# A change to a kernel

A Trainium2 kernel in raw Bass. Each change is traced through the code before it is run; then its result is given, and at the end why.

## The inputs

From the reference program:

~~~python
kernel_name = 'mk_decoder_preln_d2_seqx_r8_85d0f6'
~~~

The reference program's inputs, by name, type and shape:

~~~text
x: float32 [4, 256, 256]
ctx_512: float32 [4, 256, 64]
mask_SxS2_bk1: bool [256, 256]
mask_BxS2_bf0: bool [4, 256]
L0_attn_Wq: float32 [3, 256, 256]
L0_attn_Wk: float32 [3, 256, 256]
L0_attn_Wv: float32 [3, 256, 256]
L0_attn_fc_w: float32 [256, 256]
L0_attn_fc_b: float32 [256]
L0_xattn_W_k: float32 [64, 64]
L0_xattn_b_k: float32 [64]
L0_xattn_ln_gamma: float32 [256]
L0_xattn_ln_beta: float32 [256]
L0_ffn_W_up: float32 [16, 448, 256]
L0_ffn_W_gate: float32 [16, 448, 256]
L0_ffn_W_down: float32 [16, 256, 448]
L0_ffn_gate_inp: float32 [16, 256]
L1_attn_Wq: float32 [256, 256]
L1_attn_Wk: float32 [256, 256]
L1_attn_Wv: float32 [256, 256]
L1_attn_Wb: float32 [256, 16]
L1_attn_bb: float32 [16]
L1_attn_Wo: float32 [256, 256]
L1_xattn_Wq: float32 [64, 64]
L1_xattn_bq: float32 [64]
L1_xattn_Wk: float32 [64, 64]
L1_xattn_bk: float32 [64]
L1_ffn_gate_w: float32 [256, 64]
L1_ffn_gate_proj: float32 [64, 256, 96]
L1_ffn_up_proj: float32 [64, 256, 96]
L1_ffn_down_proj: float32 [64, 96, 256]
~~~

## The kernel

This version passes the check below. Parts that the changes do not touch are left out, as marked.

~~~python
from contextlib import ExitStack
import numpy as np
import concourse.bass as bass
from concourse import mybir
F32 = mybir.dt.float32
F32R = mybir.dt.float32r
BF16 = mybir.dt.bfloat16
F16 = mybir.dt.float16
I32 = mybir.dt.int32
U8 = mybir.dt.uint8
ALU = mybir.AluOpType
ACT = mybir.ActivationFunctionType
AX = mybir.AxisListType
P = 128
B, S, C = 4, 256, 256
TOKENS = B * S
TILES = TOKENS // P
TPB = S // P
KC = C // P
DC = 64
# ... lines 21 to 51 left out
def rsqrt(dve, link, out, v, t):
    link(dve.tensor_scalar(t.bitcast(I32), v.bitcast(I32), 1, None, ALU.logical_shift_right))
    link(dve.tensor_scalar(out.bitcast(I32), t.bitcast(I32), -1.0, float(0x5F3759DF), ALU.mult, ALU.add))
    for _ in range(3):
        link(dve.scalar_tensor_tensor(out=t, in0=out, scalar=-0.5, in1=out, op0=ALU.mult, op1=ALU.mult))
        link(dve.tensor_tensor(t, t, v, ALU.mult))
        link(dve.scalar_tensor_tensor(out=out, in0=t, scalar=1.5, in1=out, op0=ALU.add, op1=ALU.mult))
def split_matmul(pe, out, stationary, moving, start, stop):
    for n, (a, b) in enumerate(PASSES):
        last = pe.matmul(out, stationary[a], moving[b], start=start and n == 0, stop=stop and n == 2,
                         skip_group_check=True)
    return last
def prologue(nc, k, io, norm):
    sem = lambda name: stage_semaphore(nc, k, name)
    with ExitStack() as own:
        tmp = lambda name, shape, dt: own.enter_context(nc.sbuf_tensor(name, shape, dt))
        ctx_t = tmp("ctx_t", [DC + 1, TOKENS], F32)
        wkv = tmp("wkv", [DC + 1, DC], F32)
        wqx = tmp("wqx", [DC + 1, DC], F32)
        wkx = tmp("wkx", [DC + 1, DC], F32)
# ... lines 72 to 83 left out
        with nc.Block() as block:
            @block.sync
            def _(sp):
                sp.dma_start(ctx_t[0:DC, :], io["ctx_t"]).then_inc(loaded_ctx, 16)
                for tile, w, bias in ((wkv, io["x0_wt"], io["x0_b"]), (wqx, io["x1_wqt"], io["x1_bq"]),
                                      (wkx, io["x1_wkt"], io["x1_bk"])):
                    sp.dma_start(tile[0:DC, :], w).then_inc(loaded_ctx, 16)
                    sp.dma_start(tile[DC:DC + 1, :], bias.rearrange("(a n) -> a n", a=1)).then_inc(loaded_ctx, 16)
# ... lines 92 to 103 left out
            def _(pe):
                pe.wait_ge(loaded_ctx, 16 * 7)
                pe.wait_ge(ones_set, 1)
                for n, (kind, i) in enumerate(jobs):
# ... lines 108 to 116 left out
                    if kind in (KVT, QX, KX):
                        w = {KVT: wkv, QX: wqx, KX: wkx}[kind]
                        last = pe.matmul(bank[0:DC, :], w[:], ctx_t[:, i * 512:(i + 1) * 512], start=True, stop=True)
                    elif kind == KV:
                        for t in range(TILES):
                            last = pe.matmul(bank[:, t * DC:(t + 1) * DC], ctx_t[:, t * P:(t + 1) * P], wkv[:],
# ... lines 123 to 135 left out
            def _(act):
                for n, (kind, i) in enumerate(jobs):
                    bank = k.ps[:, n % 8, :]
                    act.wait_ge(product, n + 1)
                    if kind in (KVT, QX, KX):
                        out = {KVT: k.kv_t, QX: q_x, KX: k_x}[kind]
                        act.activation(out[:, i * 512:(i + 1) * 512], bank[0:DC, :], ACT.Copy).then_inc(high_out, 1)
                    elif kind == KV:
                        act.activation(k.kv[:].rearrange("p t d -> p (t d)"), bank, ACT.Copy).then_inc(high_out, 1)
# ... lines 145 to 152 left out
            def _(dve):
                dve.memset(k.one[:], 1.0)
                dve.memset(ctx_t[DC:DC + 1, :], 1.0).then_inc(ones_set, 1)
# ... lines 156 to 167 left out
def norm_tensors(nc, k, scope, whole=True):
    k.norms += 1
    k.xn = scope.enter_context(nc.sbuf_tensor(f"xn_{k.norms}", [P, TILES, C], F32))
    k.xt = [scope.enter_context(nc.sbuf_tensor(f"xt{s}_{k.norms}", [P, KC, TOKENS], F32R)) for s in range(2)]
    k.xt_whole = scope.enter_context(nc.sbuf_tensor(f"xt_whole_{k.norms}", [P, KC, TOKENS], F32)) if whole else None
class LayerNorm:
    def __init__(self, nc, k, name):
        sem = lambda what: stage_semaphore(nc, k, f"{name}_{what}")
        self.k = k
        self.stats, self.step, self.normed = sem("stats"), sem("step"), sem("normed")
        self.turned, self.high_out, self.low_out = sem("turned"), sem("high"), sem("low")
    def normalise(self, dve, arrivals=None):
# ... lines 180 to 182 left out
        for i in range(TILES):
            if arrivals is not None and i % TPB == 0:
                dve.wait_ge(arrivals[i // TPB], 16)
# ... lines 186 to 190 left out
        link(dve.tensor_scalar(k.ln_v[:], mv[:, :, 1], LN_EPS, None, ALU.add))
# ... lines 192 to 195 left out
    def split_low(self, dve):
        k, high_out, low_out = self.k, self.high_out, self.low_out
        for i in range(TILES):
            dve.wait_ge(high_out, i + 1)
            dve.tensor_tensor(k.xt[1][:, :, i * P:(i + 1) * P],
                              k.ps[:, i % 4, 0:KC * P].rearrange("p (a c) -> p a c", a=KC),
                              k.xt[0][:, :, i * P:(i + 1) * P].bitcast(F32), ALU.subtract).then_inc(low_out, 1)
    def turn(self, pe, split=True):
        k, normed, turned = self.k, self.normed, self.turned
        for i in range(TILES):
            pe.wait_ge(normed, i + 1)
            if i >= 4:
                pe.wait_ge(self.low_out if split else self.high_out, i - 3)
            for c in range(KC):
                last = pe.transpose(k.ps[:, i % 4, c * P:(c + 1) * P], k.xn[:, i, c * P:(c + 1) * P], k.ident[:])
            last.then_inc(turned, 1)
    def copy_out(self, act, split=True):
        k, turned, high_out = self.k, self.turned, self.high_out
        to = k.xt[0] if split else k.xt_whole
        for i in range(TILES):
            act.wait_ge(turned, i + 1)
            act.activation(to[:, :, i * P:(i + 1) * P],
                           k.ps[:, i % 4, 0:KC * P].rearrange("p (a c) -> p a c", a=KC), ACT.Copy)\
               .then_inc(high_out, 1)
class Router:
    def __init__(self, nc, k, name, weights, experts):
        self.k, self.weights, self.experts = k, weights, experts
    def multiply(self, pe, norm):
        k, gate_w = self.k, self.weights.gate_w
        pe.wait_ge(self.weights.gate_in, 16)
        for t in range(TILES):
            pe.wait_ge(norm.high_out, t + 1)
            for c in range(KC):
                last = pe.matmul(k.ps[:, 6, t * self.experts:(t + 1) * self.experts],
                                 k.xt_whole[:, c, t * P:(t + 1) * P], gate_w[:, c, :], start=c == 0, stop=c == KC - 1,
                                 skip_group_check=True)
        last.then_inc(self.weights.routed, 1)
def layernorm(nc, k, name, fetch=None, prepare=None, convert=None, router=None, arrivals=None, split=True, finish=None):
    norm = LayerNorm(nc, k, name)
    if router is not None:
        router = Router(nc, k, name, *router)
    with nc.Block() as block:
        @block.sync
        def _(sp):
            if fetch is not None:
                fetch(sp, norm)
        @block.gpsimd
        def _(pool):
            if prepare is not None:
                prepare(pool, norm)
        @block.vector
        def _(dve):
            norm.normalise(dve, arrivals)
            if split:
                norm.split_low(dve)
        if split or router is not None:
            @block.tensor
            def _(pe):
                norm.turn(pe, split)
                if router is not None:
                    router.multiply(pe, norm)
        @block.scalar
        def _(act):
            if convert is not None:
                convert(act)
            if split or router is not None:
                norm.copy_out(act, split)
            if finish is not None:
                finish(act, norm)
def attention0(nc, k, io):
    sem = lambda what: stage_semaphore(nc, k, f"a0_{what}")
    with ExitStack() as own:
        tmp = lambda name, shape, dt: own.enter_context(nc.sbuf_tensor(name, shape, dt))
        y = [[tmp(f"a0_y{h}{s}", [P, KC, TOKENS], F32R) for s in range(2)] for h in range(AH)]
        e32 = tmp("a0_e32", [P, 2, TPB, S], F32)
        e = [tmp(f"a0_e{s}", [P, 2, TPB, S], F32R) for s in range(2)]
        v32 = tmp("a0_v32", [P, 2, TPB, C], F32)
        v = [tmp(f"a0_v{s}", [P, 2, TPB, C], F32R) for s in range(2)]
        nmax = tmp("a0_nmax", [P, 2, TPB], F32)
        den = tmp("a0_den", [P, 2, TPB], F32)
        rden = tmp("a0_rden", [P, 2, TPB], F32)
        fcb = tmp("a0_fcb", [P, C], F32)
        y_product, y_high, y_low = sem("y_product"), sem("y_high"), sem("y_low")
        bias_in, biased = sem("bias_in"), sem("biased")
        scored, maxed, exped, e_high, e_low = sem("scored"), sem("maxed"), sem("exped"), sem("e_high"), sem("e_low")
        valued, v_done, summed, added, step = sem("valued"), sem("v_done"), sem("summed"), sem("added"), sem("step")
        y_jobs = [(h, m, half) for h in range(AH) for m in range(KC) for half in range(2)]
        its = [(b, h) for b in range(B) for h in range(AH)]
        with nc.Block() as block:
            @block.sync
            def _(sp):
                sp.dma_start(fcb[:], io["a0_fcb"].rearrange("(a n) -> a n", a=1).broadcast_to([P, C])).then_inc(bias_in, 16)
            @block.gpsimd
            def _(pool):
                pool.wait_ge(bias_in, 16)
                for t in range(TILES):
                    last = pool.tensor_tensor(k.x[:, t, :], k.x[:, t, :], fcb[:], ALU.add)
                last.then_inc(biased, 1)
            @block.tensor
            def _(pe):
                for n, (h, m, half) in enumerate(y_jobs):
                    if n >= 4:
                        pe.wait_ge(y_low, n - 3)
                    for c in range(KC):
                        last = split_matmul(pe, k.ps[:, n % 4, :],
                                            [t[:, h, c, m * P:(m + 1) * P] for t in k.m_],
                                            [t[:, c, half * 512:(half + 1) * 512] for t in k.xt],
# ... lines 303 to 319 left out
                for n, (b, h) in enumerate(its):
                    if n >= 2:
                        pe.wait_ge(exped, n - 1)
                    for m in range(TPB):
                        for c in range(KC):
                            tok = b * S + m * P
                            last = split_matmul(pe, k.ps[:, 4 + n % 2, m * S:(m + 1) * S],
                                                [t[:, c, tok:tok + P] for t in k.xt],
# ... lines 328 to 332 left out
                    for m in range(TPB):
                        for c in range(KC):
                            tok = b * S + m * P
                            last = split_matmul(pe, k.ps[:, 6 + n % 2, m * C:(m + 1) * C],
                                                [t[:, c, tok:tok + P] for t in k.xt],
# ... lines 338 to 364 left out
            def _(dve):
# ... lines 366 to 371 left out
                def add(b):
# ... lines 373 to 376 left out
                    dve.tensor_tensor(xb, k.ps[:, b % 2, :].rearrange("p (t c) -> p t c", t=TPB), xb, ALU.add)\
                       .then_inc(added, 1)
                def maxima(n):
                    dve.wait_ge(scored, n + 1)
                    if n >= 2:
                        dve.wait_ge(exped, n - 1)
                    dve.tensor_reduce(nmax[:, n % 2, :], k.ps[:, 4 + n % 2, :].rearrange("p (t c) -> p t c", t=TPB),
                                      AX.X, ALU.max, negate=True).then_inc(maxed, 1)
                maxima(0)
                for n, (b, h) in enumerate(its):
                    if n + 1 < len(its):
                        maxima(n + 1)
                    dve.wait_ge(exped, n + 1)
                    link(dve.reciprocal(rden[:, n % 2, :], den[:, n % 2, :]))
                    dve.wait_ge(valued, n + 1)
                    for m in range(TPB):
                        last = dve.tensor_scalar(v32[:, n % 2, m, :], k.ps[:, 6 + n % 2, m * C:(m + 1) * C],
                                                 rden[:, n % 2, m:m + 1], 1.0 / AH, ALU.mult, ALU.mult)
                    link(last)
                    if n >= 2:
                        dve.wait_ge(summed, n - 1)
                    link(dve.tensor_copy(v[0][:, n % 2, :, :], v32[:, n % 2, :, :]))
                    dve.tensor_tensor(v[1][:, n % 2, :, :], v32[:, n % 2, :, :], v[0][:, n % 2, :, :].bitcast(F32),
                                      ALU.subtract).then_inc(v_done, 1)
                    dve.wait_ge(e_high, n + 1)
                    dve.tensor_tensor(e[1][:, n % 2, :, :], e32[:, n % 2, :, :], e[0][:, n % 2, :, :].bitcast(F32),
                                      ALU.subtract).then_inc(e_low, 1)
                    if h == 1 and b >= 1:
                        add(b - 1)
                add(B - 1)
def cross0(nc, k, io, weights):
    sem = lambda what: stage_semaphore(nc, k, f"x0_{what}")
# ... lines 409 to 415 stand in the diff
        beta = tmp("x0_beta", [P, S], F32)
# ... lines 417 to 423 stand in the diff
        scale = float(C) ** -0.5
        with nc.Block() as block:
            @block.sync
            def _(sp):
                for tile, row in ((gamma, io["x0_gamma"]), (beta, io["x0_beta"])):
                    sp.dma_start(tile[:], row.rearrange("(a n) -> a n", a=1).broadcast_to([P, S])).then_inc(loaded, 16)
                weights.fetch_first(sp)
                sp.wait_ge(scores_out, B)
                sp.dma_start(k.scores_x, scores_x[:]).then_inc(k.scores_x_out, 16)
                sp.wait_ge(k.scores_x_out, 16)
            @block.gpsimd
            def _(pool):
                weights.prepare(pool)
# ... lines 437 to 445 stand in the diff
                    pe.wait_ge(mid_out, b + 1)
                    for t in range(TPB):
                        tok = b * S + t * P
                        last = pe.matmul(k.ps[:, 4 + b, t * S:(t + 1) * S], mid[:, tok:tok + P],
                                         k.kv_t[:, b * S:(b + 1) * S], start=True, stop=True)
                    last.then_inc(sim_product, 1)
                for b in range(B):
                    for t in range(TPB):
                        tok = b * S + t * P
                        last = pe.matmul(k.ps[:, b, t * S:(t + 1) * S], k.q_x[:, tok:tok + P],
                                         k.k_x[:, b * S:(b + 1) * S], start=True, stop=True)
                    last.then_inc(scores_product, 1)
            @block.scalar
            def _(act):
                for b in range(B):
                    act.wait_ge(mid_product, b + 1)
                    act.activation(mid[:, b * S:(b + 1) * S], k.ps[0:DC, b, 0:S], ACT.Copy, scale=scale)\
                       .then_inc(mid_out, 1)
                for b in range(B):
                    act.wait_ge(scores_product, b + 1)
                    act.activation(scores_x[:, b * TPB:(b + 1) * TPB, :].rearrange("p t s -> p (t s)"), k.ps[:, b, :],
                                   ACT.Copy, scale=float(DC) ** -0.5).then_inc(scores_out, 1)
                for t in range(TILES):
                    act.wait_ge(ready, t + 1)
                    act.activation(sim[:, t, :], sim[:, t, :], ACT.Exp, bias=nmax[:, t:t + 1],
                                   accum_out=den[:, t:t + 1]).then_inc(exped, 1)
# ... lines 472 to 481 stand in the diff
                    dve.bn_stats(k.ln_stats[:, t, :], k.ps[:, 4 + t // TPB, (t % TPB) * S:(t % TPB + 1) * S])\
                       .then_inc(stats, 1)
                for t in range(TILES):
                    dve.wait_ge(stats, t + 1)
                    last = dve.bn_aggr(k.ln_mv[:, t, :], k.ln_stats[:, t, :])
                link(last)
                link(dve.tensor_scalar(k.ln_v[:], k.ln_mv[:, :, 1], 1e-6, None, ALU.add))
                rsqrt(dve, link, k.ln_rstd[:], k.ln_v[:], k.ln_t[:])
                dve.wait_ge(loaded, 32)
                for t in range(TILES):
                    dve.scalar_tensor_tensor(out=sim[:, t, :], in0=k.ps[:, 4 + t // TPB, (t % TPB) * S:(t % TPB + 1) * S],
                                             scalar=k.ln_mv[:, t, 0:1], in1=gamma[:], op0=ALU.subtract, op1=ALU.mult)\
                        .then_inc(scaled, 1)
                for t in range(TILES):
                    dve.wait_ge(scaled, t + 1)
                    link(dve.scalar_tensor_tensor(out=sim[:, t, :], in0=sim[:, t, :], scalar=k.ln_rstd[:, t:t + 1],
                                                  in1=beta[:], op0=ALU.mult, op1=ALU.add))
                    dve.tensor_reduce(nmax[:, t:t + 1], sim[:, t, :], AX.X, ALU.max, negate=True).then_inc(ready, 1)
                for t in range(TILES):
                    dve.wait_ge(exped, t + 1)
                    link(dve.reciprocal(rden[:, t:t + 1], den[:, t:t + 1]))
                    dve.scalar_tensor_tensor(out=k.x[:, t, :], in0=sim[:, t, :], scalar=rden[:, t:t + 1],
                                             in1=k.x[:, t, :], op0=ALU.mult, op1=ALU.add).then_inc(added, 1)
                dve.wait_ge(added, TILES)
def top_weights(dve, link, k, logits, r, chosen, width, top, wait_exp, signal_exp):
    for t in range(TILES):
        last = dve.max(r.top8[:, t, :], logits[:, t, 0:width])
    link(last)
    link(dve.tensor_tensor(r.e[:], logits[:, :, 0:width],
                           r.top8[:, :, 0:1].broadcast_to([P, TILES, width]), ALU.subtract))
# ... lines 512 to 516 left out
        last = dve.match_replace(chosen[:, t, :], r.top8[:, t, :], logits[:, t, :], -r.least)
# ... lines 518 to 523 left out
    link(dve.tensor_reduce(r.sum[:], r.w[:], AX.X, ALU.add))
# ... lines 525 to 530 left out
HALF = TOKENS // 2
SLOTS = P
BLOCKS0 = (TOKENS * TOP0 - E0) // SLOTS + E0
# ... lines 534 to 542 left out
class Experts0Tables:
    def __init__(self, nc, k, io, own):
        sem = lambda what: stage_semaphore(nc, k, f"e0_{what}")
        tmp = lambda name, shape, dt: own.enter_context(nc.sbuf_tensor(f"e0_{name}", shape, dt))
        self.k, self.gate = k, io["e0_router"]
        self.gate_w = tmp("gate_w", [P, KC, E0], F32)
        self.before = tmp("before", [P, P], BF16)
# ... lines 550 to 562 left out
        self.rows = nc.dram_tensor("e0_rows", (TOKENS + SLOTS, ROW), F32, kind="Internal").ap()
        self.total = nc.dram_tensor("e0_total", (TOKENS + SLOTS, C), F32, kind="Internal").ap()
# ... lines 565 to 567 left out
    def fetch_first(self, sp):
        sp.dma_start(self.gate_w[:], self.gate.rearrange("(k p) e -> p k e", p=P)).then_inc(self.gate_in, 16)
        sp.wait_ge(self.tail_set, 1)
        for e in range(W0RING):
            self.fetch(sp, e)
    def fetch(self, sp, e):
        pair, j, ring = e // 2, e % 2, e % W0RING
        weights_in = self.weights_in[ring]
        for m in range(2):
            whole = self.sources[m][pair].rearrange("p (k n) -> p k n", k=KC)
            to = self.w[:, ring, m * KC * H0:(m + 1) * KC * H0].rearrange("p (k n) -> p k n", k=KC)
            full, rest = H0T * P * j, 2 * H0T * P + H0R * j
            sp.dma_start(to[:, :, 0:H0T * P], whole[:, :, full:full + H0T * P]).then_inc(weights_in, 16)
            sp.dma_start(to[:, :, H0T * P:H0], whole[:, :, rest:rest + H0R]).then_inc(weights_in, 16)
# ... lines 582 to 584 left out
    def prepare(self, pool):
# ... lines 586 to 601 left out
        pool.iota(self.lane_spare[:], [[0, 1]], base=TOKENS, channel_multiplier=1,
# ... lines 603 to 608 left out
        pool.iota(self.tokens[:, :, 0], [[P, TILES]], base=-TOKENS, channel_multiplier=1,
                  allow_small_or_imprecise_dtypes=True).then_inc(const_set, 1)
    def write_rows(self, sp, norm):
        k = self.k
        sp.wait_ge(self.const_set, 14)
        sp.dma_start(self.rows[TOKENS:TOKENS + SLOTS, :], self.zero[:]).then_inc(self.rows_out, 16)
        sp.dma_start(self.total[TOKENS:TOKENS + SLOTS, :], self.zero[:, 0:C]).then_inc(self.total_out, 16)
        sp.dma_start(self.total[0:TOKENS, :].rearrange("(t p) c -> p t c", p=P), k.x[:]).then_inc(self.total_out, 16)
        sp.wait_ge(norm.normed, TILES)
        sp.dma_start(self.rows[0:TOKENS, 0:C].rearrange("(t p) c -> p t c", p=P), k.xn[:]).then_inc(self.rows_out, 16)
        sp.wait_ge(self.rows_out, 16 * 2)
        sp.wait_ge(self.total_out, 16 * 2)
def experts0(nc, k, io, tables):
    sem = lambda what: stage_semaphore(nc, k, f"e0_{what}")
    with ExitStack() as own:
        tmp = lambda name, shape, dt: own.enter_context(nc.sbuf_tensor(f"e0_{name}", shape, dt))
# ... lines 625 to 661 left out
        turned, xt_out, up_product, silu_done, h_done = (sem("turned"), sem("xt_out"), sem("up_product"),
# ... lines 663 to 665 left out
        with nc.Block() as block:
            @block.sync
            def _(sp):
                sp.wait_ge(w_ready, 1)
                sp.dma_start(tables.rows[0:TOKENS, C:ROW].rearrange("(t p) c -> p t c", p=P), wt[:])\
# ... lines 671 to 676 left out
                for e in range(W0RING, E0):
                    freed = sp.value_load(last_block[0:1, e - W0RING:e - W0RING + 1], min_val=1, max_val=BLOCKS0)
                    sp.wait_ge(down_done, freed)
                    tables.fetch(sp, e)
# ... lines 681 to 685 left out
                for b in range(B):
# ... lines 687 to 689 left out
            def _(pool):
                def gather(b):
                    pool.wait_ge(id_set, b + 1)
                    if b >= XGRING:
                        pool.wait_ge(turned, b - XGRING + 1)
# ... lines 695 to 698 left out
                def scatter(b):
# ... lines 700 to 702 left out
                    pool.indirect_dma_start(out=tables.total[:, :],
                                            out_offset=bass.IndirectOffsetOnAxis(ap=ids[:, b:b + 1], axis=0),
                                            in_=y[:, b % 2, :], in_offset=None, compute_op=ALU.add)\
# ... lines 706 to 713 left out
            def _(pe):
# ... lines 715 to 732 left out
                def turn(b):
# ... lines 734 to 739 left out
                    last.then_inc(turned, 1)
# ... lines 741 to 789 left out
            def _(act):
                act.wait_ge(shifted, 1)
                act.activation(ex[:], ex[:], ACT.Exp).then_inc(exped, 1)
                def out_xt(b):
                    act.wait_ge(turned, b + 1)
# ... lines 795 to 820 left out
            def _(dve):
# ... lines 822 to 840 left out
                link(dve.tensor_reduce(wsum[:], wt[:], AX.X, ALU.add))
# ... lines 842 to 850 left out
                link(dve.tensor_reduce(needed[:], over[:], AX.X, ALU.add))
                link(dve.tensor_tensor(summand[:], needed[:].rearrange("p (o e) -> p o e", o=1).broadcast_to([P, E0, E0]),
                                       tables.upto[:], ALU.mult))
                link(dve.tensor_reduce(ends[:], summand[:], AX.X, ALU.add))
# ... lines 855 to 858 left out
                link(dve.tensor_reduce(expert_f[:], tables.past[:, :, 1:E0 + 1], AX.X, ALU.add))
# ... lines 860 to 863 left out
                link(dve.scalar_tensor_tensor(
                    out=slot[:], in0=starts[:].rearrange("p (o e) -> p o e", o=1).broadcast_to([P, TILES, E0]),
                    scalar=float(SLOTS), in1=k.ps[:, 7, 0:TILES * E0].rearrange("p (t e) -> p t e", t=TILES),
                    op0=ALU.mult, op1=ALU.add))
                link(dve.scalar_tensor_tensor(out=slot[:], in0=slot[:], scalar=SHIFT, in1=chosen[:],
                                              op0=ALU.add, op1=ALU.mult))
                def places(b):
                    some = slice(b, b + CHUNK0)
# ... lines 872 to 875 left out
                    link(dve.tensor_reduce(place[:, some, :], masked[:], AX.X, ALU.add))
                def match(b):
# ... lines 878 to 881 left out
                    dve.scalar_tensor_tensor(
# ... lines 883 to 885 left out
                        op0=ALU.add, op1=ALU.is_equal).then_inc(hit, 1)
                def name(b):
                    dve.wait_ge(listed, b + 1)
                    link(dve.tensor_copy(id_back[:], k.ps[:, 7, 0:2]))
                    link(dve.scalar_tensor_tensor(out=id_back[:, 0:1], in0=id_back[:, 1:2], scalar=tables.lane_back[:, 0:1],
                                                  in1=id_back[:, 0:1], op0=ALU.mult, op1=ALU.add))
                    dve.tensor_tensor(ids[:, b:b + 1], id_back[:, 0:1], tables.lane_spare[:], ALU.add).then_inc(id_set, 1)
# ... lines 893 to 914 left out
HN, HD = 16, 16
BLOCK = 32
# ... lines 917 to 924 left out
def attention1(nc, k, io):
    sem = lambda what: stage_semaphore(nc, k, f"a1_{what}")
    with ExitStack() as own:
        tmp = lambda name, shape, dt: own.enter_context(nc.sbuf_tensor(f"a1_{name}", shape, dt))
# ... lines 929 to 935 left out
        turned = [[half.rearrange("p (x i s) -> p x i s", x=2, i=2) for half in (region[:, 0:2 * 2 * S], region[:, 2 * 2 * S:])]
# ... lines 937 to 939 left out
        de = nc.dram_tensor("a1_de", (B, P // BLOCK, 4, HN // 4, TPB, BLOCK, BLOCK), F32, kind="Internal").ap()
        dqk = nc.dram_tensor("a1_dqk", (2, HD, HN // 2, 2, 2, S), F32, kind="Internal").ap()
        def spread_slots(sp, b):
            for m in range(3):
                for a, part in enumerate((0, 1, 0) if m == RK else (0, 0, 1)):
                    for i in range(2):
                        first = SLOT * i + HD * a
                        rows = turned[b][part][:, min(m, 1), i, :] if b < B - 1 else dqk[part, :, :, min(m, 1), i, :]
                        sp.dma_start(lt[b % 2][first:first + HD, m, :, :].bitcast(F32), rows).then_inc(slots_in[b % 2], 16)
        dy = nc.dram_tensor("a1_dy", (B, 4, HN // 4, TPB, P // BLOCK, BLOCK, BLOCK), F32, kind="Internal").ap()
# ... lines 950 to 972 left out
        with ExitStack() as first:
            norm_tensors(nc, k, first, whole=False)
# ... lines 975 to 982 left out
            def fetch(sp, norm):
# ... lines 984 to 991 left out
            def convert(act):
                act.wait_ge(w_in, 16 * 7)
                act.activation(w[0][:], w32[:], ACT.Copy).then_inc(w_split, 1)
            def prepare(pool, norm):
# ... lines 996 to 1017 left out
            layernorm(nc, k, "ln3", fetch, prepare, convert, arrivals=k.x_back)
            with nc.Block() as block:
# ... lines 1020 to 1024 left out
                def _(pool):
                    for t in range(TILES):
# ... lines 1027 to 1030 left out
                        pool.tensor_tensor(qk[:, t % 2, :, :, :, :].rearrange("p x i d g -> p x g i d"), by_pair(ra), by_pair(rb),
                                           ALU.add).then_inc(rotated, 1)
                @block.tensor
                def _(pe):
                    def project_tile(t):
# ... lines 1036 to 1038 left out
                        for at, n, bank in ((0, NW, 0), (NW, VB, 1)):
                            for c in range(KC):
                                last = split_matmul(pe, k.ps[:, 2 * (t % 3) + bank, 0:n],
                                                    [x[:, c, t * P:(t + 1) * P] for x in k.xt],
# ... lines 1043 to 1060 left out
                def _(act):
                    def high(t):
                        act.wait_ge(qk_turned, t + 1)
                        act.activation(turned[t // TPB][0][:, :, :, t % TPB * P:(t % TPB + 1) * P].rearrange("p x i s -> p (x i) s").bitcast(F32R),
# ... lines 1065 to 1074 left out
                def _(dve):
                    def low(t):
                        part = lambda n: turned[t // TPB][n][:, :, :, t % TPB * P:(t % TPB + 1) * P].rearrange("p x i s -> p (x i) s")
# ... lines 1078 to 1094 left out
                    dve.tensor_tensor(beta[:], beta[:], bb[:].rearrange("p (a h) -> p a h", a=1).broadcast_to([P, TILES, HN]),
                                      ALU.add)
# ... lines 1097 to 1099 left out
        srow = tmp("srow", [P, B, HN, TPB], F32)
# ... lines 1101 to 1116 left out
        xt = [tmp(f"xtri{j}", [P, HN // 4, BLOCKS1, BLOCK], F32) for j in range(2)]
        PAIRS1 = HN
        parts = lambda b: range(2) if b == B - 1 else range(1)
# ... lines 1120 to 1124 left out
        quarter = lambda h: slice(BLOCK * (h % 4), BLOCK * (h % 4 + 1))
# ... lines 1126 to 1137 left out
        PAIRS = PAIRS1 * B
        LAST = PAIRS1 * (B - 1) + ADD + 1
        def due(step, at):
            b, rest = divmod(step - at, PAIRS1)
            return b if rest == 0 and 0 <= b < B else -1
# ... lines 1143 to 1157 left out
        with nc.Block() as block:
            @block.gpsimd
            def _(pool):
                pool.memset(u[:], 0.0).then_inc(u_zeroed, 1)
                link = make_link(pool, d_step)
                def diagonal(b, n):
# ... lines 1164 to 1167 left out
                    for q in range(P // BLOCK):
                        for t in range(TPB):
                            col = (2 * P if t else 0) + BLOCK * q
                            rows = slice(BLOCK * q, BLOCK * (q + 1))
                            pool.tensor_copy(dg[rows, head % 4:head % 4 + 2, head // 4, t, :], e[rows, at % 2, :, col:col + BLOCK])\
                                .then_inc(diag_out, 1)
                for b in range(B):
# ... lines 1175 to 1180 left out
                    if b == B - 1:
# ... lines 1182 to 1193 left out
            def _(sp):
# ... lines 1195 to 1205 left out
                for part in range(2):
                    sp.dma_start(dqk[part].rearrange("d g x i s -> (d g) (x i s)"),
                                 turned[B - 1][part].rearrange("p x i s -> p (x i s)")).then_inc(qk_out, 16)
# ... lines 1209 to 1214 left out
                for b in range(B):
                    if b + 2 < B:
# ... lines 1217 to 1221 left out
                    if b + 1 < B:
# ... lines 1223 to 1226 left out
                    for g in range(4):
                        sp.dma_start(xt[b % 2][BLOCK * g:BLOCK * (g + 1), :, :, :].rearrange("c i s r -> c (i s) r"),
                                     dy[b, g].rearrange("i t q c r -> c (i t q) r")).then_inc(xt_in[b % 2], 16)
                    if b + 1 < B:
                        blocks_in(b + 1)
            @block.tensor
            def _(pe):
                def scores(b, n):
# ... lines 1235 to 1240 left out
                    for i in range(2):
                        g, rows = (head + i) // 2, slice(SLOT * i, SLOT * i + 3 * HD)
# ... lines 1243 to 1266 left out
                def turn_s(b):
# ... lines 1268 to 1273 left out
                    for q in range(P // BLOCK):
                        rows = slice(BLOCK * q, BLOCK * (q + 1))
# ... lines 1276 to 1301 left out
                def solve_block(b, s, part):
                    q = s % 4
                    rows = slice(BLOCK * q, BLOCK * (q + 1))
                    if s == 0 and part == 0:
# ... lines 1306 to 1308 left out
                        pe.wait_ge(et_out, 2 * PAIRS1 * b + (HN if b < B - 1 else 2 * HN))
# ... lines 1310 to 1315 left out
                    for h in heads_of(b, part):
                        right = rhs[quarter(h), h // 4, :] if s else vq[quarter(h), 0, TPB * b, h // 4, :]
                        last = pe.matmul(k.ps[quarter(h), bank_of(part), 256 + h // 4 * HD:256 + (h // 4 + 1) * HD],
                                         xt[b % 2][quarter(h), h // 4, s, :], right, start=True, stop=True,
                                         skip_group_check=True)
                    last.then_inc(u_product, done_by(b))
                def attend(b, heads):
                    if heads[0] == 0:
                        pe.wait_ge(u_out, 16 * (b + 1))
                        pe.wait_ge(et_out, 2 * PAIRS1 * (b + 1))
                        if b + 1 < B:
                            pe.wait_ge(s_in, b + 2)
                    a = et[QK][b % 2]
                    for h in heads:
                        rows = slice(2 * HD * (h % 8 // 2), 2 * HD * (h % 8 // 2 + 1))
# ... lines 1331 to 1373 left out
            def _(act):
                def exps(b, n):
# ... lines 1376 to 1382 left out
                    for i in range(2):
                        bank = k.ps[:, 2 * (at % 2) + i, :]
                        for t, cols in ((0, slice(0, P)), (1, slice(P, E1COLS))):
# ... lines 1386 to 1415 left out
            def _(dve):
                link = make_link(dve, done_step)
                dve.wait_ge(u_zeroed, 1)
                def maxima(b, n):
# ... lines 1420 to 1422 left out
                    for t, cols in ((0, slice(0, P)), (1, slice(P, E1COLS))):
# ... lines 1424 to 1444 left out
                def invert(b, steps):
                    for kind, a, z in steps:
                        n = z - a
                        if (kind, a) == ("W", 0) and b < B - 1:
# ... lines 1449 to 1462 left out
                        last = dve.tensor_reduce(to, terms, AX.X, ALU.add, negate=negate)
# ... lines 1464 to 1473 left out
                def right_side(b, s, part):
# ... lines 1475 to 1481 left out
                    some = slice(heads_of(b, part)[0] // 4, (heads_of(b, part)[-1] + 1) // 4)
# ... lines 1483 to 1488 left out
                def out_u(b, s, part):
                    t, q = s // 4, s % 4
                    rows = slice(BLOCK * q, BLOCK * (q + 1))
# ... lines 1492 to 1514 left out
                def add(b):
                    dve.wait_ge(wo_product, b + 1)
                    xb = k.x[:, TPB * b:TPB * (b + 1), :]
                    dve.tensor_tensor(xb, k.ps[:, 7, :].rearrange("p (t c) -> p t c", t=TPB), xb, ALU.add).then_inc(added, 1)
                for step in range(LAST):
# ... lines 1520 to 1527 left out
                    for b, columns in events(step, HALVES):
                        if b == B - 1:
# ... lines 1530 to 1534 left out
                    if due(step, WEIGH_O) >= 0:
                        weigh_o(due(step, WEIGH_O))
                    if due(step, ADD) >= 0:
                        add(due(step, ADD))
                    if due(step, FACTORS) >= 0:
                        factors(due(step, FACTORS))
                    if due(step, S_IN) >= 0:
                        bring_s(due(step, S_IN))
def cross1(nc, k, io, weights):
    sem = lambda what: stage_semaphore(nc, k, f"x1_{what}")
    with ExitStack() as own:
        tmp = lambda name, shape, dt: own.enter_context(nc.sbuf_tensor(f"x1_{name}", shape, dt))
        scores = tmp("scores", [P, TILES, S], F32)
        query_mask = tmp("query_mask", [P, TPB, S], U8)
        key_mask = tmp("key_mask", [P, B, S], U8)
        query_far = tmp("query_far", [P, TPB, S], BF16)
        key_far = tmp("key_far", [P, B, S], BF16)
        identb = tmp("identb", [P, P], BF16)
        nmax = tmp("nmax", [P, TILES], F32)
        den = tmp("den", [P, TILES], F32)
        loaded, step, ready, exped, mask_set = sem("loaded"), sem("step"), sem("ready"), sem("exped"), sem("mask_set")
        mask_in, mask_cast = sem("mask_in"), sem("mask_cast")
        far = lambda t: k.ps[:, t // TPB, (t % TPB) * S:(t % TPB + 1) * S]
        def fetch(sp, norm):
            sp.dma_start(query_mask[:], io["x1_mask"].rearrange("(t p) s -> p t s", p=P)).then_inc(mask_in, 16)
            sp.dma_start(key_mask[:], io["x1_pad"].rearrange("(a b) s -> a b s", a=1).broadcast_to([P, B, S]))\
              .then_inc(mask_in, 16)
            sp.dma_start(scores[:], k.scores_x).then_inc(loaded, 16)
            weights.fetch_first(sp)
        def convert(act):
            act.activation(identb[:], k.ident[:], ACT.Copy).then_inc(mask_cast, 1)
            act.wait_ge(mask_in, 32)
            act.activation(query_far[:], query_mask[:], ACT.Copy, scale=MASKED).then_inc(mask_cast, 1)
            act.activation(key_far[:], key_mask[:], ACT.Copy, scale=MASKED).then_inc(mask_cast, 1)
        layernorm(nc, k, "ln4", fetch, weights.prepare, convert, split=False)
        with nc.Block() as block:
            @block.tensor
            def _(pe):
                pe.wait_ge(mask_cast, 3)
                for b in range(B):
                    for t in range(TPB * b, TPB * (b + 1)):
                        pe.matmul(far(t), identb[:], query_far[:, t % TPB, :], start=True, stop=False, skip_group_check=True)
                        last = pe.matmul(far(t), identb[:], key_far[:, b, :], start=False, stop=True, skip_group_check=True)
                    last.then_inc(mask_set, 1)
            @block.scalar
            def _(act):
                for t in range(TILES):
                    act.wait_ge(ready, t // TPB + 1)
                    act.activation(scores[:, t, :], scores[:, t, :], ACT.Exp, bias=nmax[:, t:t + 1]).then_inc(exped, 1)
                weights.spread_out(act)
            @block.vector
            def _(dve):
                link = make_link(dve, step)
                dve.wait_ge(loaded, 16)
                for b in range(B):
                    tiles = slice(TPB * b, TPB * (b + 1))
                    link(dve.tensor_tensor(scores[:, tiles, :], scores[:, tiles, :], k.xn[:, tiles, :], ALU.mult))
                    dve.wait_ge(mask_set, b + 1)
                    link(dve.tensor_tensor(scores[:, tiles, :], scores[:, tiles, :],
                                           k.ps[:, b, :].rearrange("p (t s) -> p t s", t=TPB), ALU.add))
                    dve.tensor_reduce(nmax[:, tiles], scores[:, tiles, :], AX.X, ALU.max, negate=True).then_inc(ready, 1)
                for t in range(TILES):
                    dve.wait_ge(exped, t + 1)
                    link(dve.scalar_tensor_tensor(out=scores[:, t, :], in0=far(t), scalar=-0.5, in1=scores[:, t, :],
                                                  op0=ALU.is_gt, op1=ALU.mult, accum_out=den[:, t:t + 1]))
                    link(dve.reciprocal(den[:, t:t + 1], den[:, t:t + 1]))
                    last = dve.scalar_tensor_tensor(out=k.x[:, t, :], in0=scores[:, t, :], scalar=den[:, t:t + 1],
                                                    in1=k.x[:, t, :], op0=ALU.mult, op1=ALU.add)
                link(last)
# ... lines 1604 to 1607 left out
class Experts1Weights:
    def __init__(self, nc, k, io, own):
        sem = lambda what: stage_semaphore(nc, k, f"e1_{what}")
        tmp = lambda name, shape, dt: own.enter_context(nc.sbuf_tensor(f"e1_{name}", shape, dt))
# ... lines 1612 to 1618 left out
        self.x_whole = k.xt_whole
        self.xb = tmp("xb", [P, KC, TOKENS], BF16)
        self.h = [tmp(f"h{j}", [P, TOKENS], BF16) for j in range(2)]
# ... lines 1622 to 1625 left out
    def fetch(self, sp, i, j):
# ... lines 1627 to 1630 left out
    def fetch_first(self, sp):
        sp.dma_start(self.gate_w[:], self.gate.rearrange("(k p) e -> p k e", p=P)).then_inc(self.gate_in, 16)
        for j in range(RING):
            self.fetch(sp, 0, j)
    def prepare(self, pool, norm):
        pool.tensor_tensor(self.pattern[:], self.k.ident[:, 0:E1], self.k.ident[:, E1:P], ALU.add).then_inc(self.pattern_set, 1)
# ... lines 1637 to 1642 left out
    def convert(self, act):
# ... lines 1644 to 1647 left out
    def finish(self, act, norm):
        act.wait_ge(norm.high_out, TILES)
        act.activation(self.xb[:], self.x_whole[:], ACT.Copy).then_inc(self.x_cast, 1)
def experts1(nc, k, io, out, weights):
    sem = lambda what: stage_semaphore(nc, k, f"e1_{what}")
    with ExitStack() as own:
        tmp = lambda name, shape, dt: own.enter_context(nc.sbuf_tensor(f"e1_{name}", shape, dt))
        w, spread, cast_done, weights_in, routed = (weights.w, weights.spread, weights.cast_done, weights.weights_in,
                                                    weights.routed)
# ... lines 1657 to 1662 left out
        w_turned = tmp("w_turned", [P, TOKENS], F16)
        xb, h, zeroed, x_cast = weights.xb, weights.h, weights.zeroed, weights.x_cast
# ... lines 1665 to 1674 left out
        with nc.Block() as block:
            @block.sync
            def _(sp):
                with sp.Fori(1, CHUNKS // RING) as i:
                    for j in range(RING):
                        sp.wait_ge(cast_done, RING * i + j + 1)
                        weights.fetch(sp, i, j)
# ... lines 1682 to 1686 left out
            def _(pool):
                with pool.Fori(1, CHUNKS // RING) as i:
                    for j in range(RING):
                        pool.wait_ge(weights_in[j], 16 * i + 16)
                        pool.wait_ge(down_done, RING * i + j + 2)
                        weights.cast(pool, j)
            @block.tensor
            def _(pe):
# ... lines 1695 to 1710 left out
                pe.wait_ge(weights.spread_set, 1)
                with pe.Fori(0, CHUNKS // RING) as i:
                    for j in range(RING):
                        n = RING * i + j
                        pe.wait_ge(cast_done, n + RING + 1)
                        for half in range(2):
                            tok = slice(half * HALF, (half + 1) * HALF)
                            ring = lambda kind: k.ps[:, (3 * (2 * j + half) + kind) % 4, :]
                            pe.wait_ge(h_done, 2 * n + half + 1)
                            for c in range(KC):
                                last = pe.matmul(ring(0), w[:, j, c * P:(c + 1) * P], xb[:, c, tok],
# ... lines 1722 to 1724 left out
                            pe.matmul(ring(1), spread[:, bass.ds(n * P, P)], w_turned[:, tok], start=True, stop=True)\
                              .then_inc(w_product, 1)
                            pe.wait_ge(sw_done, 2 * n + half + 1)
                            for c in range(KC):
                                last = pe.matmul(ring(2), w[:, j, C + c * P:C + (c + 1) * P], xb[:, c, tok],
# ... lines 1730 to 1754 left out
            def _(dve):
# ... lines 1756 to 1766 left out
                with dve.Fori(0, CHUNKS // RING) as i:
                    for j in range(RING):
                        for half in range(2):
                            n = 2 * j + half
                            tok = slice(half * HALF, (half + 1) * HALF)
# ... lines 1772 to 1779 left out
                            dve.tensor_tensor(h[j % 2][:, tok], k.ps[:, (3 * n + 2) % 4, :], sw[:, half, :], ALU.mult)\
                               .then_inc(h_done, 1)
                for t in range(TILES):
                    dve.wait_ge(ob_out, t + 1)
                    dve.tensor_tensor(k.x[:, t, :], k.x[:, t, :], ob[:, t, :], ALU.add).then_inc(rounded, 1)
def build_program(nc, io, out):
    with ExitStack() as ctx:
        k = State(ctx)
        sb = lambda name, shape, dt: ctx.enter_context(nc.sbuf_tensor(name, shape, dt))
        k.ps = ctx.enter_context(nc.psum_tensor("ps", [P, 8, 512], F32))
        k.x = sb("x", [P, TILES, C], F32)
        k.ident = sb("ident", [P, P], F32)
        k.one = sb("one", [P, 1], F32)
        k.ln_stats = sb("ln_stats", [P, TILES, 6], F32)
        k.ln_mv = sb("ln_mv", [P, TILES, 2], F32)
        k.ln_rstd = sb("ln_rstd", [P, TILES], F32)
        k.ln_t = sb("ln_t", [P, TILES], F32)
        k.ln_v = sb("ln_v", [P, TILES], F32)
        k.scores_x = nc.dram_tensor("scores_x", (P, TILES, S), F32, kind="Internal").ap()
        k.scores_x_out = ctx.enter_context(nc.semaphore("scores_x_out"))
        k.x_back = [ctx.enter_context(nc.semaphore(f"x_back{b}")) for b in range(B)]
        with ExitStack() as early:
            norm_tensors(nc, k, early)
            sbe = lambda name, shape, dt: early.enter_context(nc.sbuf_tensor(name, shape, dt))
            k.kv_t = sbe("kv_t", [DC, TOKENS], F32)
            k.kv = sbe("kv", [P, TILES, DC], F32)
            k.q_x = sbe("q_x", [DC, TOKENS], F32)
            k.k_x = sbe("k_x", [DC, TOKENS], F32)
            with ExitStack() as first:
                sbf = lambda name, shape, dt: first.enter_context(nc.sbuf_tensor(name, shape, dt))
                k.m_ = [sbf(f"m_{s}", [P, AH, KC, C], F32R) for s in range(2)]
                k.g_ = [sbf(f"g_{s}", [P, AH, KC, C], F32R) for s in range(2)]
# ... lines 1812 to 1818 stand in the diff
            experts0(nc, k, io, tables0)
        release_semaphores(nc, k)
        attention1(nc, k, io)
        with ExitStack() as late:
            norm_tensors(nc, k, late)
            release_semaphores(nc, k)
            weights1 = Experts1Weights(nc, k, io, late)
            cross1(nc, k, io, weights1)
            layernorm(nc, k, "ln5", convert=weights1.convert, router=(weights1, E1), split=False, finish=weights1.finish)
            experts1(nc, k, io, out, weights1)
def expert_pairs(w, down=False):
    pairs = w.reshape(PAIRS, 2, H0, C)
    rows = np.concatenate([pairs[:, 0, 0:384], pairs[:, 1, 0:384], pairs[:, 0, 384:], pairs[:, 1, 384:]], axis=1)
    if down:
        return np.ascontiguousarray(rows.reshape(PAIRS, HP, P, C).transpose(0, 2, 1, 3)).reshape(PAIRS, P, HP * C)
    return np.ascontiguousarray(rows.reshape(PAIRS, HP * P, KC, P).transpose(0, 3, 2, 1)).reshape(PAIRS, P, HP * C)
def expert_chunks(gate, up, down):
    inward = lambda w: w.transpose(1, 0, 2).reshape(KC, P, CHUNKS, P).transpose(2, 1, 0, 3).reshape(CHUNKS, P, C)
    return np.ascontiguousarray(np.concatenate([inward(gate), inward(up), down.reshape(CHUNKS, P, C)], axis=2))
def rope_tables():
    half = HD // 2
    freq = (np.float32(1.0) / np.float32(10000.0) ** (np.arange(half, dtype=np.float32) / np.float32(half)))
    angle = np.arange(S, dtype=np.float32)[:, None] * freq.astype(np.float32)[None, :]
    cos, sin = np.cos(angle).astype(np.float32), np.sin(angle).astype(np.float32)
    tables = np.stack([np.concatenate([cos, cos], 1), np.concatenate([-sin, sin], 1)], axis=1)
    return np.ascontiguousarray(tables * np.float32(0.5))
def laid_out(a):
    t = lambda name, *axes: np.ascontiguousarray(np.transpose(np.asarray(a[name]), axes))
    whole = lambda name: np.ascontiguousarray(np.asarray(a[name]))
    return {
        "x": whole("x"),
        "ctx_t": t("ctx_512", 2, 0, 1).reshape(DC, TOKENS),
        "a0_wq": whole("L0_attn_Wq"), "a0_wk": whole("L0_attn_Wk"), "a0_wv": whole("L0_attn_Wv"),
        "a0_fct": t("L0_attn_fc_w", 1, 0), "a0_fcb": whole("L0_attn_fc_b"),
        "x0_wt": t("L0_xattn_W_k", 1, 0), "x0_b": whole("L0_xattn_b_k"),
        "x0_gamma": whole("L0_xattn_ln_gamma"), "x0_beta": whole("L0_xattn_ln_beta"),
        "x1_wqt": t("L1_xattn_Wq", 1, 0), "x1_bq": whole("L1_xattn_bq"),
        "x1_wkt": t("L1_xattn_Wk", 1, 0), "x1_bk": whole("L1_xattn_bk"),
        "a1_wq": whole("L1_attn_Wq"), "a1_wk": whole("L1_attn_Wk"), "a1_wv": whole("L1_attn_Wv"),
        "a1_wb": whole("L1_attn_Wb"), "a1_bb": whole("L1_attn_bb"), "a1_wo": whole("L1_attn_Wo"),
        "rope": rope_tables(),
        "x1_mask": whole("mask_SxS2_bk1"), "x1_pad": whole("mask_BxS2_bf0"),
        "e1_router": whole("L1_ffn_gate_w"),
        "e1_w": expert_chunks(whole("L1_ffn_gate_proj"), whole("L1_ffn_up_proj"), whole("L1_ffn_down_proj")),
# ... lines 1863 to 1867 left out
def kernel(**inputs):
# ... lines 1869 to 1875 left out
    out = nc.dram_tensor("out", (B, S, C), F32, kind="ExternalOutput").ap()
# ... lines 1877 to 1879 left out
~~~

## The check

Each version is built for the chip and then run in the instruction-level simulator with its race detector on. The run must end, and the outputs must be finite and agree with the reference within bounds. A version can fail by a data race, a semaphore race, a deadlock, NaN or inf, wrong values, a read of memory that it has not written, or a refusal by the build. The simulator fills memory that was never written with NaN and refuses most reads of bytes that still belong to an earlier tile.

## Change 1, to the kernel above

~~~diff
--- before.py
+++ after.py
@@ -409,7 +409,6 @@
     with ExitStack() as own:
         tmp = lambda name, shape, dt: own.enter_context(nc.sbuf_tensor(name, shape, dt))
         mid = tmp("x0_mid", [DC, TOKENS], F32)
-        p32 = tmp("x0_p32", [P, KC, TOKENS], F32)
         sim = tmp("x0_sim", [P, TILES, S], F32)
         scores_x = tmp("scores_x_sb", [P, TILES, S], F32)
         gamma = tmp("x0_gamma", [P, S], F32)
@@ -417,7 +416,7 @@
         nmax = tmp("x0_nmax", [P, TILES], F32)
         den = tmp("x0_den", [P, TILES], F32)
         rden = tmp("x0_rden", [P, TILES], F32)
-        loaded, whole, mid_product, mid_out = sem("loaded"), sem("whole"), sem("mid_product"), sem("mid_out")
+        loaded, mid_product, mid_out = sem("loaded"), sem("mid_product"), sem("mid_out")
         sim_product, stats, step, ready, exped, added = (sem("sim_product"), sem("stats"), sem("step"), sem("ready"),
                                                          sem("exped"), sem("added"))
         scaled, scores_product, scores_out = sem("scaled"), sem("scores_product"), sem("scores_out")
@@ -437,9 +436,8 @@
             @block.tensor
             def _(pe):
                 for b in range(B):
-                    pe.wait_ge(whole, b + 1)
                     for c in range(KC):
-                        last = pe.matmul(k.ps[0:DC, b, 0:S], k.kv[:, b * TPB + c, :], p32[:, c, b * S:(b + 1) * S],
+                        last = pe.matmul(k.ps[0:DC, b, 0:S], k.kv[:, b * TPB + c, :], k.xt_whole[:, c, b * S:(b + 1) * S],
                                          start=c == 0, stop=c == KC - 1)
                     last.then_inc(mid_product, 1)
                 for b in range(B):
@@ -472,10 +470,6 @@
             @block.vector
             def _(dve):
                 link = make_link(dve, step)
-                for b in range(B):
-                    tok = slice(b * S, (b + 1) * S)
-                    dve.tensor_tensor(p32[:, :, tok], k.xt[0][:, :, tok].bitcast(F32), k.xt[1][:, :, tok].bitcast(F32),
-                                      ALU.add).then_inc(whole, 1)
                 for t in range(TILES):
                     if t % TPB == 0:
                         dve.wait_ge(sim_product, t // TPB + 1)
@@ -1812,7 +1806,7 @@
                 prologue(nc, k, io, LayerNorm(nc, k, "ln0"))
                 attention0(nc, k, io)
             release_semaphores(nc, k)
-            layernorm(nc, k, "ln1")
+            layernorm(nc, k, "ln1", split=False)
             tables0 = Experts0Tables(nc, k, io, early)
             cross0(nc, k, io, tables0)
             layernorm(nc, k, "ln2", tables0.write_rows, router=(tables0, E0), split=False)
~~~

### Trace

1. The diff, in order.
 - `cross0` loses the SBUF tensor `p32`, [128, 2, 1024] F32.
 - The semaphore `whole` is dropped from the tuple.
 - The tensor block loses `pe.wait_ge(whole, b + 1)`, and the moving operand becomes `k.xt_whole[:, c, b * S:(b + 1) * S]`.
 - The vector block loses four `tensor_tensor` adds of `k.xt[0]` and `k.xt[1]` into `p32`, with their increments.
 - `build_program` calls `layernorm(nc, k, "ln1", split=False)`.

2. Space and names. `p32` took 2 * 1024 * 4 = 8192 bytes per partition, now released, and nothing is added. The printed uses of `whole` are its creation, its wait and its increment, and all go together. `k.xt_whole` exists: `norm_tensors(nc, k, early)` takes `whole=True` by default. No build trouble arises here.

3. Operand legality. For b = 0, c = 0 the stationary operand is `k.kv[:, 0, :]`, [128, 64] F32. The moving operand is `k.xt_whole[:, 0, 0:256]`, [128, 256] F32. Both lie in SBUF with 128 partitions, and the output is `k.ps[0:64, 0, 0:256]`, 1 KiB of one bank. For b = 3, c = 1 the slices are `k.kv[:, 7, :]` and columns 768 to 1023, inside 1024. The old operand had the same shape and dtype. The form is legal.

4. The removed waits. `whole` ordered the DVE adds before the matmuls. With the adds gone, does PE still need ordering against some writer? The writer would have to sit in the preceding `layernorm` block, so the next point is who writes `xt_whole` there.

5. `layernorm` with split=False and router=None. The vector block runs `norm.normalise(dve, arrivals)` and skips `split_low`. The tensor block is guarded by `if split or router is not None:`, which is False or False, so it is not created and `turn` never runs. In the scalar block the same test guards `norm.copy_out(act, split)`, which is also skipped. `fetch`, `prepare`, `convert` and `finish` are None. So ln1 writes `k.xn` and no transposed copy at all. No wait hangs either: `normed` simply has no waiter in this block.

6. Could `copy_out` have run with the whole target elsewhere before? `to = k.xt[0] if split else k.xt_whole` is the printed line that chooses it. The printed calls with split=False on the early tensors are ln1, where it is skipped, and ln2, where `router=(tables0, E0)` makes the guard true. The ln2 call stands after `cross0`, too late for the read.

7. Could the ln0 pass leave data there? `attention0` multiplies `for t in k.xt` with both halves, so ln0 has to fill `k.xt[0]` and `k.xt[1]`. The prologue's own calls are in lines left out. No printed line before `cross0` writes `xt_whole`, and even such a write would hold the ln0 rows, not the ln1 rows of the updated `k.x`. Correct values are therefore excluded by step 5 alone.

8. Following the read. At b = 0, c = 0 PE takes all 128 partitions and columns 0 to 255 of `xt_whole`. `k.xn`, `k.xt` and `xt_whole` are separately held for the whole `early` scope, and no stage reuses these bytes while they are held. Before `early` only the persistent tensors were entered, and they remain live. The bytes are thus never written, and the simulator fills such bytes with NaN. This happens on every schedule, at the first matmul of `cross0`. If it were let through, bank 0 would hold NaN, ACT would copy it into `mid`, and `sim`, its statistics and `k.x` would follow.

9. Remaining places. The DVE block now starts on `dve.wait_ge(sim_product, 1)`; that increment follows `mid_out`, which follows `mid_product`, all still issued. `link` values are relative to its own step semaphore, and the removed adds did not use `link`. `k.kv` is written by the prologue's ACT copy. Nothing here deadlocks.

10. Weighing. The certain fault is that the guard skips both `turn` and `copy_out`, so `cross0` consumes `xt_whole` before any printed writer. NaN downstream is the consequence, while the unwritten read comes first. The forecast is a read of unwritten memory, with NaN on the way as the nearest alternative label.

Verdict before the run: it reads memory that it has not written, or goes out of bounds (chance of passing: 2 in 100).

### Result

The version read memory that it had not written, or went out of bounds.

~~~text
RuntimeError: Attempt to read data for sbuf tensor xt_whole_1 (id: 17) accessed memory that's uninitialized
~~~

## Trying a fix

Step 5 found the fault: with `split=False` and no router, ln1 skips `turn` and `copy_out`. The message's `xt_whole_1` is the tensor of the first `norm_tensors` call, read by the first matmul of `cross0`. A separate `whole` flag can request the transposes without affecting ln4.

~~~diff
--- before.py
+++ after.py
@@ -231,5 +231,6 @@
                                  skip_group_check=True)
         last.then_inc(self.weights.routed, 1)
-def layernorm(nc, k, name, fetch=None, prepare=None, convert=None, router=None, arrivals=None, split=True, finish=None):
+def layernorm(nc, k, name, fetch=None, prepare=None, convert=None, router=None, arrivals=None, split=True, finish=None,
+              whole=False):
     norm = LayerNorm(nc, k, name)
     if router is not None:
@@ -249,5 +250,5 @@
             if split:
                 norm.split_low(dve)
-        if split or router is not None:
+        if split or whole or router is not None:
             @block.tensor
             def _(pe):
@@ -259,5 +260,5 @@
             if convert is not None:
                 convert(act)
-            if split or router is not None:
+            if split or whole or router is not None:
                 norm.copy_out(act, split)
             if finish is not None:
@@ -1807,5 +1808,5 @@
                 attention0(nc, k, io)
             release_semaphores(nc, k)
-            layernorm(nc, k, "ln1", split=False)
+            layernorm(nc, k, "ln1", split=False, whole=True)
             tables0 = Experts0Tables(nc, k, io, early)
             cross0(nc, k, io, tables0)
~~~

ln1 now makes eight transposes and eight copies, filling all 1024 columns of `xt_whole` before `cross0`. From the fifth tile PE waits on `high_out`, as in ln2, so the four banks are reused safely. The remaining risk is ordering across the block boundary after `whole` was removed; `attention0` already reads `k.xt` across such a boundary without a wait for the last `low_out`. No tensor is added, and ln4 keeps its default. Chance of passing: 94 in 100.

The patched version passed the check.

The pass confirms that the ln1 transposes and copies supply the data `cross0` reads, with no further fault in the simulator; the patched version was not run on a chip. This is a cure and keeps the whole change. Both guards, the parameter and the call were tested only together. The try's comparison with `attention0` rests in part on left-out lines: the prologue's calls that fill `k.xt` for ln0, and the blocks they stand in, are not printed. "eight transposes and eight copies" miscounts: `turn` runs `for c in range(KC)` for each of eight tiles, so there are sixteen transposes and eight copies.

## Why change 1 failed

The rule is that bytes must be written before they are read; it comes from the stated check. The missing write comes from the code. Before the change, ln1 ran with its default `split=True`: `copy_out` filled `k.xt[0]`, `split_low` filled `k.xt[1]`, and the four DVE adds built `p32` from both, with `whole` ordering them before the matmuls.

On a chip (not run) the same code would multiply by whatever the SBUF bytes held, since nothing computes the ln1 transpose. The code alone shows the result would be wrong.

The trace in hindsight. The forecast was right. Step 5 decided it by evaluating the guard with `split=False` and no router, and step 8 carried that to the read in `cross0`; both hold on these points. Step 7 left open whether omitted prologue lines might fill `xt_whole`; the message settles that bytes read there were uninitialized. Step 5's claim that ln1 writes `k.xn`, and step 9's that `link` counts on its own `step` semaphore, rest in part on left-out lines. Step 9's finding of no deadlock agrees with the pass of the patched version. The NaN spread in step 8 was not run, since the read was refused. No second fault was named, and none showed.

To carry over. When a flag is changed on a shared stage and a consumer moves to another output buffer, evaluate every guard in that stage with this call's exact arguments and confirm that the writer of the new buffer runs.
